# A change to a kernel

A Trainium2 kernel in Tile for eight cores. Each change is traced through the code before it is run; then its result is given, and at the end why.

## The inputs

From the reference program:

~~~python
kernel_name = 'mk_adaln_d2_jaxref_r4_6d753e'
~~~

The reference program's inputs, by name, type and shape, before any split over the cores:

~~~text
L0_attn_X: bfloat16 [2, 2048, 256]
L0_attn_W_q: bfloat16 [256, 256]
L0_attn_W_k: bfloat16 [256, 256]
L0_attn_W_v: bfloat16 [256, 256]
L0_attn_W_o: bfloat16 [256, 256]
L0_ffn_gate_w: bfloat16 [8, 256]
L0_ffn_expert_w: bfloat16 [8, 256, 256]
L0_c: bfloat16 [2, 256]
L0_wmod: bfloat16 [256, 1536]
L1_attn_key: bfloat16 [512, 4, 256]
L1_attn_value: bfloat16 [512, 4, 256]
L1_attn_u_w: bfloat16 [512, 256]
L1_attn_u_b: bfloat16 [512]
L1_attn_v_w: bfloat16 [512, 256]
L1_attn_v_b: bfloat16 [512]
L1_attn_o_w: bfloat16 [256, 512]
L1_attn_o_b: bfloat16 [256]
L1_attn_pos: bfloat16 [8, 511]
L1_attn_zero: bfloat16 [8, 1]
L1_attn_neg: bfloat16 [8, 511]
L1_ffn_ln_w: bfloat16 [256]
L1_ffn_Wg: bfloat16 [256, 8]
L1_ffn_bg: bfloat16 [8]
L1_ffn_W1a: bfloat16 [8, 256, 1024]
L1_ffn_b1a: bfloat16 [8, 1024]
L1_ffn_W1b: bfloat16 [8, 256, 1024]
L1_ffn_b1b: bfloat16 [8, 1024]
L1_ffn_W2: bfloat16 [8, 1024, 256]
L1_ffn_b2: bfloat16 [8, 256]
L1_c: bfloat16 [2, 256]
L1_wmod: bfloat16 [256, 1536]
~~~

## The kernel

This version passes the check below. Parts that the changes do not touch are left out, as marked.

~~~python
import contextlib
import numpy as np
import ml_dtypes
import concourse.bass as bass
import concourse.tile as tile
from concourse import mybir
from concourse.kernels.custom_comms.mesh import tile_mesh_allgather_device, tile_mesh_alltoall_device
F32 = mybir.dt.float32
BF = mybir.dt.bfloat16
AF = mybir.ActivationFunctionType
OP = mybir.AluOpType
AX = mybir.AxisListType
RG = [list(range(8))]
NPBF = ml_dtypes.bfloat16
# ... lines 15 to 21 left out
def _consts():
# ... lines 23 to 48 left out
    ident = np.eye(128, dtype=np.float32)
    tri = (np.arange(128)[None, :] >= np.arange(128)[:, None]).astype(np.float32)
    tri4 = np.concatenate([tri, tri], 1)
    ones = np.ones((128, 128), np.float32)
    zz = np.zeros((128, 128), np.float32)
    c128 = np.concatenate([ident, tri4, ones, zz, ident, zz], 1)
    sel = np.zeros((8, 8 * 128 + 512), np.float32)
    for e in range(8):
        sel[e, e * 128 : (e + 1) * 128] = 1.0
# ... lines 58 to 64 stand in the diff
    nc = tc.nc
    V, S, G, T = nc.vector, nc.scalar, nc.gpsimd, nc.tensor
    out = outs[0]
    perm_np, rope_np, c128_np, sel_np, rev_np, gd_np = _consts()
# ... lines 69 to 71 left out
    sel_d = nc.inline_tensor(sel_np.astype(NPBF), name="sel_c")
    gd_d = nc.inline_tensor(gd_np.astype(NPBF), name="gd_c")
    rev_d = nc.inline_tensor(rev_np[:, :16].copy(), name="rev_c")
    pid_d = nc.inline_tensor((np.arange(8) // 4).astype(np.float32).reshape(8, 1), name="pid_c")
# ... lines 76 to 82 stand in the diff
        ap = ea.enter_context(tc.sbuf_pool(name="ap", bufs=1))
        wa_ = ea.enter_context(tc.sbuf_pool(name="wka", bufs=2))
        def big(shape, dt=F32):
            return ps.tile(shape, dt, tag="S", name="psS")
        def gen(shape, dt=F32):
            return po.tile(shape, dt, tag="g", name="psG")
        def ld(eng, shape, src, name, dt=BF, pool=None):
            t = (pool or cp).tile(shape, dt, name=name)
            eng.dma_start(t[:], src)
            return t
        def bc(ap2, shape):
            return ap2.rearrange("p (a o) -> p a o", o=1).broadcast_to(shape)
        X = ins["L0_attn_X"]
        xb = X[bass.ds(pid // 4, 1)].rearrange("b (t p) d -> p (b t) d", p=128)
        def slot(tag, n=6144):
            return cp.tile([128, n], BF, tag=tag, name=tag)
        bh = slot("slot_bh", 8192)
        batch_x = bh[:, 0:4096].rearrange("p (a b) -> p a b", a=16)
        hT = bh[:, 4096:8192].rearrange("p (a b) -> p a b", a=2)
# ... lines 102 to 107 left out
        nc.sync.dma_start(batch_x[:, 0:4, :], xb[:, 0:4, :])
        for l in range(2):
            for b in range(2):
                nc.scalar.dma_start(cT[l][:, :, b : b + 1], ins[f"L{l}_c"][b].rearrange("(k p o) -> p k o", p=128, o=1))
        nc.gpsimd.dma_start(wm[0][:, :, 0:512], wmv[0][:, :, 0:512])
        c128 = ld(nc.sync, [128, 896], c128_d[:, :], "c128")
        wq = ld(nc.gpsimd, [64, 256], ins["L0_attn_W_q"][:, :], "wq", pool=ap)
# ... lines 115 to 120 stand in the diff
        for q in range(1, 4):
            nc.sync.dma_start(batch_x[:, 4 * q : 4 * q + 4, :], xb[:, 4 * q : 4 * q + 4, :])
            nc.sync.dma_start(rope[:, :, q * 512 : (q + 1) * 512], rope_d[:, :, q * 512 : (q + 1) * 512])
        nc.sync.dma_start(wm[0][:, :, 512:1536], wmv[0][:, :, 512:1536])
        nc.sync.dma_start(wm[1], wmv[1])
        xo = cp.tile([128, 2, 2, 256], BF, name="xo")
# ... lines 127 to 133 stand in the diff
        ew = wts[:, 0:4096].rearrange("p (e k h) -> p e k h", e=8, k=2)
        nc.sync.dma_start(ew, ins["L0_ffn_expert_w"].rearrange("e (k p) h -> p e k h", p=128))
        rev = ld(nc.sync, [128, 2, 8], rev_d[:, :].rearrange("p (a b) -> p a b", a=2), "rev", F32)
        uw = wts[:, 4096:5120].rearrange("p (k h) -> p k h", k=4)
        nc.sync.dma_start(uw, ins["L1_attn_u_w"].rearrange("(k p) h -> p k h", p=128))
        vw = wts[:, 5120:6144].rearrange("p (k h) -> p k h", k=4)
        nc.sync.dma_start(vw, ins["L1_attn_v_w"].rearrange("(k p) h -> p k h", p=128))
        ow = ld(nc.sync, [128, 2, 512], ins["L1_attn_o_w"].rearrange("(k p) h -> p k h", p=128), "ow", pool=ap)
# ... lines 142 to 152 left out
        b1 = ap.tile([128, 128], BF, name="b1")
# ... lines 154 to 156 left out
        w1a, w1b, w2 = [], [], []
        def load_expert(e, t):
            w1a.append(t[:, 0:2048].rearrange("p (k f) -> p k f", k=2))
            w1b.append(t[:, 2048:4096].rearrange("p (k f) -> p k f", k=2))
            w2.append(t[:, 4096:6144].rearrange("p (k f) -> p k f", k=8))
            nc.sync.dma_start(w1a[e], ins["L1_ffn_W1a"][e].rearrange("(k p) f -> p k f", p=128))
            nc.sync.dma_start(w1b[e], ins["L1_ffn_W1b"][e].rearrange("(k p) f -> p k f", p=128))
            nc.sync.dma_start(w2[e], ins["L1_ffn_W2"][e].rearrange("(k p) f -> p k f", p=128))
        ident = c128[:, 0:128]
        tri2 = c128[:, 128:384].rearrange("p (a b) -> p a b", a=2)
        ones = c128[:, 384:512]
        def idpad(k):
# ... lines 169 to 174 stand in the diff
        for l in range(2):
            th = ap.tile([128, 2, 2], F32, name=f"th{l}")
            S.activation(th[:], cT[l][:], AF.Tanh, scale=0.5)
            sf = ap.tile([128, 2, 2], F32, name=f"sf{l}")
            cf = ap.tile([128, 2, 2], F32, name=f"cf{l}")
            V.tensor_scalar(cf[:], cT[l][:], 0.5, None, OP.mult)
# ... lines 181 to 183 left out
            sl = ap.tile([128, 2, 2], BF, name=f"sl{l}")
            V.tensor_sub(sl[:], sf[:], sh[:])
            sil.append((sh, sl))
        modT = [cp.tile([128, 12, 2], F32, name=f"modT{l}") for l in range(2)]
# ... lines 188 to 211 left out
        ma = ap.tile([128, 4], F32, name="ma")
# ... lines 213 to 221 left out
        def ln_apply(dst, src, n, wkp, nm):
            st = wkp.tile([128, n, 6], F32, name=f"st{nm}")
            mv = wkp.tile([128, n, 2], F32, name=f"mv{nm}")
            rs = wkp.tile([128, n], F32, name=f"rs{nm}")
            for i in range(n):
                V.bn_stats(st[:, i, :], src[:, i, :])
                V.bn_aggr(mv[:, i, :], st[:, i, :])
            V.tensor_scalar(rs[:], mv[:, :, 1], 1e-5, None, OP.add)
            G.tensor_tensor(rs[:], rs[:], mhalf[:, 0:n], OP.pow)
            for i in range(n):
                V.tensor_scalar(dst[:, i, :], src[:, i, :], mv[:, i, 0:1], rs[:, i : i + 1], OP.subtract, OP.mult)
        qT = ap.tile([128, 2048], BF, name="qT")
# ... lines 234 to 259 stand in the diff
                pq = gen([128, 512])
# ... lines 261 to 355 stand in the diff
            n = len(blocks)
            c = dst.shape[-1]
            for i in range(0, n, 8):
                g = min(8, n - i)
                pt = gen([128, 8, c], BF)
                for q in range(g):
                    blk = blocks[i + q]
# ... lines 363 to 368 stand in the diff
        vwT = cp.tile([128, 8, 128], BF, name="vwT")
        owT = cp.tile([128, 8, 128], BF, name="owT")
        gwT = cp.tile([128, 2, 8], BF, name="gwT")
        rT = cp.tile([128, 10], F32, name="rT")
        rTh = cp.tile([128, 10], F32, name="rTh")
        b1T = cp.tile([128, 2, 8, 8], F32, name="b1T")
# ... lines 375 to 460 stand in the diff
            for b in range(2):
                V.scalar_tensor_tensor(junk[:], h[:, b, :], 1.0 / 256, h[:, b, :], OP.mult, OP.mult, accum_out=ss[:, b : b + 1])
            return ss
        def first_max(lg, nm):
            mx = wk.tile([128, 2], F32, name=f"mx{nm}")
            V.tensor_reduce(mx[:], lg[:], AX.X, OP.max)
            msk = wk.tile([128, 2, 8], F32, name=f"msk{nm}")
            V.tensor_tensor(msk[:], lg[:], bc(mx[:], [128, 2, 8]), OP.is_ge)
            V.tensor_mul(msk[:], msk[:], rev[:])
            m2 = wk.tile([128, 2], F32, name=f"m2{nm}")
            V.tensor_reduce(m2[:], msk[:], AX.X, OP.max)
# ... lines 472 to 493 stand in the diff
                    T.matmul(pl[:, b, :], lhsT=h2T[:, k, b * 128 : (b + 1) * 128], rhs=gwT[:, k, :], start=(k == 0), stop=(k == 1))
            lg = wk.tile([128, 2, 8], F32, name="lg0")
            V.tensor_copy(lg[:], pl[:])
# ... lines 497 to 529 stand in the diff
            V.tensor_scalar(r[:], r[:], 1e-8, None, OP.add)
            V.reciprocal(r[:], r[:])
# ... lines 532 to 538 stand in the diff
                for mp in range(2):
                    pu = gen([128, 2, 256])
                    th = wk.tile([128, 2, 256], BF, name="th")
                    av = wk.tile([128, 2, 256], BF, name="av")
                    for mm in range(2):
                        m = 2 * mp + mm
                        for k in range(2):
# ... lines 546 to 555 stand in the diff
                    m = 2 * mp + mm
                    v0, v1 = vT[:, m, 0:128], vT[:, m, 128:256]
                    T.matmul(py[:, mm, 0:128], lhsT=mixd[:, m, 0, :], rhs=v0, start=True, stop=False)
# ... lines 559 to 565 stand in the diff
                    T.matmul(pz[:, b, :], lhsT=uy[:, m, b * 128 : (b + 1) * 128], rhs=owT[:, 2 * m : 2 * m + 2, :], start=(m == 0), stop=False)
                T.matmul(pz[:, b, :], lhsT=ones[0:1, :], rhs=ob[:], start=False, stop=True)
# ... lines 568 to 573 stand in the diff
            V.tensor_scalar(r4[:], ms[:], float(np.finfo(np.float32).eps), None, OP.add)
            G.tensor_tensor(r4[:], r4[:], mhalf[:, 0:2], OP.pow)
# ... lines 576 to 582 stand in the diff
                    T.matmul(pl[:, b, :], lhsT=xmT[:, k, b * 128 : (b + 1) * 128], rhs=wg[:, k, :], start=(k == 0), stop=False)
                T.matmul(pl[:, b, :], lhsT=ones[0:1, :], rhs=bg[:], start=False, stop=True)
            lg = wk.tile([128, 2, 8], F32, name="lg")
            V.tensor_copy(lg[:], pl[:])
            m1, oh1 = first_max(lg, "b")
            lgm = wk.tile([128, 2, 8], F32, name="lgm")
# ... lines 589 to 598 stand in the diff
            V.tensor_tensor(oh1[:], oh1[:], bc(wa[:], [128, 2, 8]), OP.mult)
            V.tensor_tensor(oh2[:], oh2[:], bc(wb[:], [128, 2, 8]), OP.mult)
# ... lines 601 to 620 stand in the diff
                    for wi, w in enumerate((w1a[e], w1b[e])):
                        for k in range(2):
# ... lines 623 to 648 stand in the diff
~~~

## The check

Each version is built for the chip and then run in the instruction-level simulator with its race detector on. The run must end, and the outputs must be finite and agree with the reference within bounds. A version can fail by a data race, a semaphore race, a deadlock, NaN or inf, wrong values, a read of memory that it has not written, or a refusal by the build. The simulator fills memory that was never written with NaN and refuses most reads of bytes that still belong to an earlier tile. Tile gives a tile its slot at its first write; tiles of one tag take their slots in the order in which the code first writes them, while other ready work may be reordered; a deadlock over slots is found when the kernel is built.

## Change 1, to the kernel above

~~~diff
--- before.py
+++ after.py
@@ -58,7 +58,7 @@
         sel[e, 1024 + e * 64 : 1024 + (e + 1) * 64] = 1.0
     neg = -1e30 * (np.arange(128)[None, :] > np.arange(128)[:, None]).astype(np.float32)
     hsel = np.repeat(np.eye(4, dtype=np.float32), 32, 0)
-    gd = np.concatenate([neg, hsel], 1)
+    gd = np.concatenate([neg, neg.T, hsel], 1)
     rev = np.tile(8.0 - np.arange(8, dtype=np.float32), (128, 4))
     return perm, rope, c128, sel, rev, gd
 def kernel(tc, ins, outs):
@@ -76,7 +76,7 @@
     pid = nc.sync.partition_id()
     with contextlib.ExitStack() as es:
         cp = es.enter_context(tc.sbuf_pool(name="cp", bufs=1))
-        ps = es.enter_context(tc.psum_pool(name="ps", bufs=2))
+        ps = es.enter_context(tc.psum_pool(name="ps", bufs=4))
         po = es.enter_context(tc.psum_pool(name="po", bufs=3))
         wk = es.enter_context(tc.sbuf_pool(name="wkb", bufs=1))
         ea = contextlib.ExitStack()
@@ -115,6 +115,7 @@
         wkk = ld(nc.gpsimd, [64, 256], ins["L0_attn_W_k"][:, :], "wkk", pool=ap)
         wv = ld(nc.gpsimd, [64, 256], ins["L0_attn_W_v"][:, :], "wv", pool=ap)
         perm = ld(nc.sync, [64, 448], perm_d[:, :], "perm", pool=ap)
+        gd = ld(nc.gpsimd, [128, 260], gd_d[:, :], "gd", pool=ap)
         pidp = ap.tile([128, 1], F32, name="pidp")
         nc.sync.dma_start(pidp[:], pid_d[bass.ds(pid, 1), :].to_broadcast([128, 1]))
         nc.sync.dma_start(rope[:, :, 0:512], rope_d[:, :, 0:512])
@@ -127,7 +128,6 @@
         xr = X.rearrange("b (j r p) d -> r p j b d", j=2, r=8)
         for j in range(2):
             nc.sync.dma_start(xo[:, j], xr[bass.ds(pid, 1)][0, :, j])
-        gd = ld(nc.sync, [128, 132], gd_d[:, :], "gd", pool=ap)
         sel = ld(nc.sync, [8, 1536], sel_d[:, :], "sel")
         wo = ld(nc.sync, [128, 2, 256], ins["L0_attn_W_o"].rearrange("(k p) d -> p k d", p=128), "wo", pool=ap)
         gw = ld(nc.sync, [8, 256], ins["L0_ffn_gate_w"][:, :], "gw", pool=ap)
@@ -169,6 +169,8 @@
             return c128[:, 640 - 128 * k : 896 - 128 * k]
         half = cp.tile([128, 4], F32, name="half")
         V.memset(half[:], 0.5)
+        econ = cp.tile([128, 2], F32, name="econ")
+        V.memset(econ[:], float(np.e))
         mhalf = cp.tile([128, 4], F32, name="mhalf")
         V.memset(mhalf[:], -0.5)
         sil = []
@@ -234,26 +236,33 @@
         kTm = ap.tile([128, 4, 2048], BF, name="kTm")
         G.memset(kTm[:, :, 0:512], 0.0)
         fb = ap.tile([128, 8, 64], BF, name="fb")
-        nm = ap.tile([4, 2, 4], F32, name="nm")
+        nm = ap.tile([128, 2, 16, 4], F32, name="nm")
         va = ap.tile([128, 16, 4, 17], BF, name="va")
         G.memset(va[:, :, :, 16:17], 1.0)
         G.memset(kTm[:, :, 512:2048], 0.0)
         G.memset(fb[:], 0.0)
         snd = [cp.tile([128, 8, 64], BF, name=f"snd{j}") for j in range(2)]
         rcv = [cp.tile([128, 8, 64], BF, name=f"rcv{j}") for j in range(2)]
+        def ln_in(q):
+            xn = wa_.tile([128, 4, 256], BF, name="xn", bufs=2)
+            ln_apply(xn, batch_x[:, 4 * q : 4 * q + 4, :], 4, wa_, "a")
+            xns[q] = xn
+        pnorm = {}
         def stage_a(q):
             sl = slice(q * 512, (q + 1) * 512)
-            bx = batch_x[:, 4 * q : 4 * q + 4, :]
-            xn = wa_.tile([128, 4, 256], BF, name="xn", bufs=1)
-            ln_apply(xn, bx, 4, wa_, "a")
+            xn = xns[q]
+            pts = []
             for k in range(2):
                 pt = gen([128, 512], BF)
                 for i in range(4):
                     T.transpose(pt[:, i * 128 : (i + 1) * 128], xn[:, i, k * 128 : (k + 1) * 128], ident)
-                if q == 0 and k == 0:
-                    S.activation(hT[:, k, sl], pt[:], AF.Identity, bias=ma[:, k : k + 1], scale=ma[:, 2 + k : 3 + k])
+                pts.append(pt)
+            for k in range(2):
+                if q == 0:
+                    S.activation(hT[:, k, sl], pts[k][:], AF.Identity, bias=ma[:, k : k + 1], scale=ma[:, 2 + k : 3 + k])
                 else:
-                    V.tensor_scalar(hT[:, k, sl], pt[:], ma[:, 2 + k : 3 + k], ma[:, k : k + 1], OP.mult, OP.add)
+                    V.tensor_scalar(hT[:, k, sl], pts[k][:], ma[:, 2 + k : 3 + k], ma[:, k : k + 1], OP.mult, OP.add)
+            yield 1.8
             k1 = wa_.tile([128, 512], F32, name="k1", bufs=1)
             k2 = wa_.tile([128, 512], F32, name="k2", bufs=1)
             for r, dst in ((1, k1), (2, k2), (0, None)):
@@ -261,95 +270,126 @@
                 for k in range(2):
                     T.matmul(pq[:], lhsT=wqT[:, k, 128 * r : 128 * r + 128], rhs=hT[:, k, sl], start=(k == 0), stop=(k == 1))
                 V.tensor_mul(dst[:] if dst is not None else qT[:, sl], pq[:], rope[:, r, sl])
-            kc = wa_.tile([128, 512], BF, name="kc", bufs=2)
-            G.tensor_add(kc[:], k1[:], k2[:])
-            for h in range(4):
-                V.tensor_copy(kTm[32 * h : 32 * h + 32, h, sl], kc[32 * h : 32 * h + 32, :])
-            kcs.append(kc)
+                if r == 2:
+                    kc = wa_.tile([128, 512], BF, name="kc", bufs=2)
+                    G.tensor_add(kc[:], k1[:], k2[:])
+                yield 0.6
             pv = gen([128, 4, 64])
             for i in range(4):
                 t = 4 * q + i
                 for k in range(2):
                     T.matmul(pv[:, i, :], lhsT=hT[:, k, t * 128 : (t + 1) * 128], rhs=wqT[:, k, 384:448], start=(k == 0), stop=(k == 1))
-            V.tensor_copy(va[:, 4 * q : 4 * q + 4, :, 0:16], pv[:].rearrange("p i (h d) -> p i h d", h=4))
-            for i, src in enumerate((qT[:, sl], kc[:])):
+            if q == 0:
+                S.copy(va[:, 4 * q : 4 * q + 4, :, 0:16], pv[:].rearrange("p i (h d) -> p i h d", h=4))
+            else:
+                V.tensor_copy(va[:, 4 * q : 4 * q + 4, :, 0:16], pv[:].rearrange("p i (h d) -> p i h d", h=4))
+            for h in range(4):
+                V.tensor_copy(kTm[32 * h : 32 * h + 32, h, sl], kc[32 * h : 32 * h + 32, :])
+            ready_a.add(q)
+            if q < 3:
+                ln_in(q + 1)
+            sqs = []
+            for src in (qT[:, sl], kc[:]):
                 sq = wa_.tile([128, 512], BF, name="sq", bufs=2)
                 G.tensor_mul(sq[:], src, src)
-                pn = gen([4, 512])
-                T.matmul(pn[:], lhsT=gd[:, 128:132], rhs=sq[:], start=True, stop=True)
-                V.tensor_reduce(nm[:, i, q : q + 1], pn[:], AX.X, OP.max)
+                sqs.append(sq)
+            yield 2.6
+            pn = gen([128, 2, 4, 4])
+            for i in range(2):
+                for t in range(4):
+                    T.matmul(pn[:, i, t, :], lhsT=sqs[i][:, t * 128 : (t + 1) * 128], rhs=gd[:, 256:260], start=True, stop=True)
+            V.tensor_copy(nm[:, :, 4 * q : 4 * q + 4, :], pn[:])
+            yield 0.8
         def guard():
-            nx = ap.tile([4, 2], F32, name="nx")
-            V.tensor_reduce(nx[:], nm[:], AX.X, OP.max)
+            nx = ap.tile([128, 2, 4], BF, name="nx")
+            V.tensor_reduce(nx[:], nm[:].rearrange("p i t h -> p i h t"), AX.X, OP.max)
+            yield 0.6
+            pn = gen([4, 2, 128], BF)
+            for i in range(2):
+                T.transpose(pn[:, i, :], nx[:, i, :], ident)
+            n2 = ap.tile([4, 2], F32, name="n2")
+            V.tensor_reduce(n2[:], pn[:], AX.X, OP.max)
             npd = ap.tile([4, 1], BF, name="npd")
-            V.tensor_tensor(npd[:], nx[:, 0:1], nx[:, 1:2], OP.mult)
+            V.tensor_tensor(npd[:], n2[:, 0:1], n2[:, 1:2], OP.mult)
+            yield 1.2
             pn = gen([128, 1])
             T.matmul(pn[:], lhsT=ones[0:4, :], rhs=npd[:], start=True, stop=True)
             okf = ap.tile([128, 1], F32, name="okf")
             V.tensor_scalar(okf[:], pn[:], 2.0 * 16.0 * 3600.0, None, OP.is_le)
             flg = ap.tile([128, 1], mybir.dt.int32, name="flg")
             V.tensor_scalar(flg[:], okf[:], -1.0, 1.0, OP.mult, OP.add)
-            return flg
+            flags.append(flg)
+            yield 0.6
         def true_max(qc):
             mn = wa_.tile([128, 4, 4], BF, name="mn", bufs=1)
-            mc = wa_.tile([128, 2], F32, name="mc")
+            mc = wa_.tile([128, 5], F32, name="mc")
             pt = gen([4, 512], BF)
             for i in range(4):
                 qt = 4 * qc + i
                 for h in range(4):
-                    nch = qt // 8 + 1
+                    nch = qt // 4 + 1
                     for c in range(nch):
-                        nk = min(1024, (qt + 1) * 128 - 1024 * c)
-                        sp = big([128, 1024])
-                        last = c == nch - 1
-                        full = nk - 128 if last else nk
+                        nk = min(512, (qt + 1) * 128 - 512 * c)
+                        sp = big([128, 512])
+                        full = nk - 128 if c == nch - 1 else nk
                         qs = qT[:, qt * 128 : (qt + 1) * 128]
-                        for c0 in range(0, full, 512):
-                            n = min(512, full - c0)
-                            T.matmul(sp[:, c0 : c0 + n], lhsT=qs, rhs=kTm[:, h, 1024 * c + c0 : 1024 * c + c0 + n], start=True, stop=True)
-                        if last:
+                        if full:
+                            T.matmul(sp[:, 0:full], lhsT=qs, rhs=kTm[:, h, 512 * c : 512 * c + full], start=True, stop=True)
+                        if full < nk:
                             T.matmul(sp[:, full:nk], lhsT=qs, rhs=kTm[:, h, qt * 128 : (qt + 1) * 128], start=True, stop=False)
                             T.matmul(sp[:, full:nk], lhsT=ident, rhs=gd[:, 0:128], start=False, stop=True)
                         V.tensor_reduce(mc[:, c : c + 1], sp[:, 0:nk], AX.X, OP.max)
-                    if nch == 2:
-                        V.tensor_tensor(mc[:, 0:1], mc[:, 0:1], mc[:, 1:2], OP.max)
-                    V.tensor_scalar(mn[:, i, h : h + 1], mc[:, 0:1], -1.0, None, OP.mult)
+                    V.tensor_reduce(mc[:, 4:5], mc[:, 0:nch], AX.X, OP.max)
+                    V.tensor_scalar(mn[:, i, h : h + 1], mc[:, 4:5], -1.0, None, OP.mult)
                 T.transpose(pt[:, i * 128 : (i + 1) * 128], mn[:, i, :], ident)
             mT = wa_.tile([4, 512], BF, name="mTq", bufs=1)
             V.tensor_copy(mT[:], pt[:])
             return mT
-        def attn(qc, mT=None, dst=None):
-            if dst is None:
-                dst = snd[qc // 2]
-            o = po.tile([128, 4, 4, 17], F32, tag="o", name="psO", bufs=1)
-            first = True
-            for kt in range(4 * qc + 4):
-                q0 = max(kt, 4 * qc)
-                w = (4 * qc + 4 - q0) * 128
-                for hp in range(2):
-                    sp = big([128, 2, 512])
-                    for hh in range(2):
-                        h = 2 * hp + hh
-                        T.matmul(sp[:, hh, 0:w], lhsT=kTm[:, h, kt * 128 : (kt + 1) * 128],
-                                 rhs=qT[:, q0 * 128 : q0 * 128 + w], start=True, stop=(mT is None))
+        LAG = 2
+        def attn(chunks, mTs=None, dsts=None, done=None):
+            pend = []
+            o = {}
+            def pv(item):
+                qc, kt, h, q0, pT, first, last = item
+                if first:
+                    o[qc] = gen([128, 4, 4, 17]) if mTs else po.tile([128, 4, 4, 17], F32, tag="o", name="psO", bufs=1)
+                for qt in range(q0, 4 * qc + 4):
+                    T.matmul(o[qc][:, qt - 4 * qc, h, :], lhsT=pT[:, (qt - q0) * 128 : (qt - q0 + 1) * 128], rhs=va[:, kt, h, :],
+                             start=(first and qt == q0), stop=(kt == qt), skip_group_check=True)
+                if last:
+                    rc = wa_.tile([128, 4, 4], F32, name="rc")
+                    V.reciprocal(rc[:], o[qc][:, :, :, 16])
+                    dst = dsts[qc // 2]
+                    for i in range(4):
+                        V.tensor_tensor(dst[:, (qc % 2) * 4 + i, :].rearrange("p (h d) -> p h d", h=4), o[qc][:, i, :, 0:16],
+                                        bc(rc[:, i, :], [128, 4, 16]), OP.mult)
+                    if done:
+                        done(qc)
+            for qc in chunks:
+                yield ("need", qc)
+                mT = mTs(qc) if mTs else None
+                n = 4 * qc + 4
+                for kt in range(n):
+                    q0 = max(kt, 4 * qc)
+                    w = (4 * qc + 4 - q0) * 128
+                    for h in range(4):
+                        sp = big([128, 512])
+                        diag = kt >= 4 * qc
+                        if diag:
+                            T.matmul(sp[:, 0:128], lhsT=ident, rhs=gd[:, 128:256], start=True, stop=False, skip_group_check=True)
+                        T.matmul(sp[:, 0:w], lhsT=kTm[:, h, kt * 128 : (kt + 1) * 128], rhs=qT[:, q0 * 128 : q0 * 128 + w],
+                                 start=not diag, stop=(mT is None), skip_group_check=True)
                         if mT is not None:
-                            T.matmul(sp[:, hh, 0:w], lhsT=sel[0:4, h * 128 : (h + 1) * 128],
-                                     rhs=mT[:, 512 - w : 512], start=False, stop=True)
-                    pT = wa_.tile([128, 2, 512], BF, name="pT", bufs=6)
-                    S.activation(pT[:, :, 0:w], sp[:, :, 0:w], AF.Exp, scale=0.25)
-                    if kt >= 4 * qc:
-                        G.tensor_mul(pT[:, :, 0:128], pT[:, :, 0:128], tri2)
-                    for qt in range(q0, 4 * qc + 4):
-                        for hh in range(2):
-                            h = 2 * hp + hh
-                            T.matmul(o[:, qt - 4 * qc, h, :], lhsT=pT[:, hh, (qt - q0) * 128 : (qt - q0 + 1) * 128],
-                                     rhs=va[:, kt, h, :], start=first, stop=(kt == qt), skip_group_check=True)
-                            first = False
-            rc = wa_.tile([128, 4, 4], F32, name="rc")
-            V.reciprocal(rc[:], o[:, :, :, 16])
-            for i in range(4):
-                V.tensor_tensor(dst[:, (qc % 2) * 4 + i, :].rearrange("p (h d) -> p h d", h=4), o[:, i, :, 0:16],
-                                bc(rc[:, i, :], [128, 4, 16]), OP.mult)
+                            T.matmul(sp[:, 0:w], lhsT=sel[0:4, h * 128 : (h + 1) * 128], rhs=mT[:, 512 - w : 512], start=False, stop=True,
+                                     skip_group_check=True)
+                        pT = wa_.tile([128, 512], BF, name="pT", bufs=8)
+                        S.activation(pT[:, 0:w], sp[:, 0:w], AF.Exp, scale=0.25)
+                        pend.append((qc, kt, h, q0, pT, kt == 0 and h == 0, kt == n - 1 and h == 3))
+                        if len(pend) > LAG:
+                            pv(pend.pop(0))
+                        yield w / 1200.0 + 0.06
+            while pend:
+                pv(pend.pop(0))
         def exchange(j):
             tile_mesh_alltoall_device(tc, rcv[j][:], snd[j][:], replica_groups=RG)
         def tr_group(blocks, dst):
@@ -363,6 +403,7 @@
                     r = blk.shape[0]
                     T.transpose(pt[:, q, :], blk, ident[0:r, 0:r])
                 V.tensor_copy(dst[:, i : i + g, :], pt[:, 0:g, :])
+                yield 1.2
         woT = cp.tile([128, 4, 128], BF, name="woT")
         ewT = cp.tile([128, 32, 128], BF, name="ewT")
         uwT = cp.tile([128, 8, 128], BF, name="uwT")
@@ -375,86 +416,140 @@
         mixd = cp.tile([128, 4, 3, 128], BF, name="mixd")
         mbc = [cp.tile([128, 6, 2, 256], BF, name=f"mbc{l}") for l in range(2)]
         def prep_bcast(l, c):
+            dgs = []
+            for b in range(2):
+                for k in range(2):
+                    dg = wa_.tile([128, 128], BF, name="dg", bufs=8)
+                    G.tensor_scalar(dg[:], ident, modT[l][:, 2 * c + k, b : b + 1], 1.0, OP.mult, OP.mult)
+                    dgs.append(dg)
+            yield 1.8
             pg = gen([128, 2, 256])
             for b in range(2):
                 for k in range(2):
-                    dg = wa_.tile([128, 128], BF, name="dg", bufs=4)
-                    G.tensor_scalar(dg[:], ident, modT[l][:, 2 * c + k, b : b + 1], 1.0, OP.mult, OP.mult)
-                    T.matmul(pg[:, b, k * 128 : (k + 1) * 128], lhsT=ones, rhs=dg[:], start=True, stop=True)
+                    T.matmul(pg[:, b, k * 128 : (k + 1) * 128], lhsT=ones, rhs=dgs[2 * b + k][:], start=True, stop=True)
             V.tensor_copy(mbc[l][:, c], pg[:])
         def prep():
-            tr_group([wo[:, ke, kd * 128 : (kd + 1) * 128] for kd in range(2) for ke in range(2)], woT[:])
-            tr_group([gw[:, k * 128 : (k + 1) * 128] for k in range(2)], gwT[:])
+            yield from tr_group([wo[:, ke, kd * 128 : (kd + 1) * 128] for kd in range(2) for ke in range(2)], woT[:])
+            marks.add("p_wo")
+            yield from tr_group([gw[:, k * 128 : (k + 1) * 128] for k in range(2)], gwT[:])
             mods(0, 4, 12)
+            yield 1.5
+            for c in (2, 3, 4):
+                yield from prep_bcast(0, c)
+            marks.add("p_bc0")
+            yield from prep_bcast(0, 5)
+            marks.add("p_bc0b")
+            yield from tr_group([ew[:, e, kf, kh * 128 : (kh + 1) * 128] for e in range(8) for kh in range(2) for kf in range(2)], ewT[:])
+            marks.add("p_ew")
             mods(1, 0, 12)
-            for c in (2, 3, 4, 5):
-                prep_bcast(0, c)
-            tr_group([ew[:, e, kf, kh * 128 : (kh + 1) * 128] for e in range(8) for kh in range(2) for kf in range(2)], ewT[:])
-            tr_group([uw[:, m, kh * 128 : (kh + 1) * 128] for kh in range(2) for m in range(4)], uwT[:])
-            tr_group([vw[:, m, kh * 128 : (kh + 1) * 128] for kh in range(2) for m in range(4)], vwT[:])
-            tr_group([ow[:, me, kf * 128 : (kf + 1) * 128] for kf in range(4) for me in range(2)], owT[:])
-            for c in range(6):
-                prep_bcast(1, c)
+            yield 1.5
+            for c in (0, 1):
+                yield from prep_bcast(1, c)
+            marks.add("p_bc1")
+            yield from tr_group([vw[:, m, kh * 128 : (kh + 1) * 128] for kh in range(2) for m in range(4)], vwT[:])
+            yield from tr_group([uw[:, m, kh * 128 : (kh + 1) * 128] for kh in range(2) for m in range(4)], uwT[:])
             pt = gen([128, 10], BF)
             T.transpose(pt[:], rows[0:10, :], ident[0:10, 0:10])
             V.tensor_copy(rT[:], pt[:])
             V.tensor_scalar(rTh[:], rT[:], 0.5, None, OP.mult)
-            pt = gen([128, 128], BF)
-            T.transpose(pt[:], b1[:], ident)
-            V.tensor_copy(b1T[:].rearrange("p a b c -> p (a b c)"), pt[:])
+            marks.add("p_uv")
+            yield from prep_bcast(1, 2)
+            marks.add("p_bc1b")
             pc = gen([128, 4, 3])
             for m in range(4):
                 T.matmul(pc[:, m, :], lhsT=sel[:, 1024 + m * 128 : 1024 + (m + 1) * 128], rhs=zpn[:], start=True, stop=True)
             coef = ap.tile([128, 4, 3], F32, name="coef")
-            V.tensor_scalar(coef[:], pc[:], 0.25, None, OP.mult)
+            V.tensor_copy(coef[:], pc[:])
             for m in range(4):
                 for j in range(3):
                     G.tensor_scalar(mixd[:, m, j, :], ident, coef[:, m, j : j + 1], 1.0, OP.mult, OP.mult)
-        kcs = []
-        stage_a(0)
-        attn(0)
-        stage_a(1)
-        attn(1)
-        stage_a(2)
-        stage_a(3)
-        flg = guard()
-        unsafe = nc.values_load(flg[0:1, 0:1], min_val=0, max_val=1)
-        with tc.If(unsafe > 0):
-            for qc in range(4):
-                attn(qc, true_max(qc), None if qc < 2 else fb)
-        exchange(0)
-        load_expert(0, slot("slot_w0"))
-        load_expert(1, slot("slot_rope"))
-        load_expert(2, slot("slot_bh", 8192))
-        prep()
-        load_expert(3, slot("slot_wm"))
-        load_expert(4, slot("slot_wts"))
-        attn(2)
-        attn(3)
-        V.copy_predicated(snd[1][:].rearrange("p a b -> p (a b)"), flg[:].broadcast_to([128, 512]), fb[:].rearrange("p a b -> p (a b)"))
-        exchange(1)
-        ea.close()
-        bp = es.enter_context(tc.sbuf_pool(name="bp", bufs=1, reuse_waits="tile"))
-        for e in range(5, 8):
-            load_expert(e, bp.tile([128, 6144], BF, name=f"late{e}"))
+            yield 1.0
+            marks.add("p_mix")
+            yield from tr_group([ow[:, me, kf * 128 : (kf + 1) * 128] for kf in range(4) for me in range(2)], owT[:])
+            marks.add("p_ow")
+            for c in (3, 4, 5):
+                yield from prep_bcast(1, c)
+            pt = gen([128, 128], BF)
+            T.transpose(pt[:], b1[:], ident)
+            V.tensor_copy(b1T[:].rearrange("p a b c -> p (a b c)"), pt[:])
+        marks = set()
+        sides = []
+        clock = [0.0]
+        def step_side(sd):
+            g = sd[1]
+            try:
+                r = next(g)
+            except StopIteration:
+                sides.remove(sd)
+                return
+            if isinstance(r, str):
+                sd[2] = r
+            else:
+                sd[0] = clock[0] + r
+        def run_ready():
+            for sd in list(sides):
+                n = 0
+                while sd in sides and sd[0] <= clock[0] and n < 20:
+                    if sd[2] is not None:
+                        if sd[2] not in marks:
+                            break
+                        sd[2] = None
+                    step_side(sd)
+                    n += 1
+        def advance():
+            live = [sd for sd in sides if sd[2] is None or sd[2] in marks]
+            assert live, [sd[2] for sd in sides]
+            clock[0] = max(clock[0], min(sd[0] for sd in live))
+            run_ready()
+        def add_side(g, delay=0.0):
+            sides.append([clock[0] + delay, g, None])
+        def weave(main, hook=None):
+            for m in main:
+                if isinstance(m, tuple):
+                    while m[1] not in ready_a:
+                        advance()
+                else:
+                    clock[0] += m
+                    run_ready()
+                    if hook:
+                        hook()
+        def flush(key=None):
+            while sides and (key is None or key not in marks):
+                advance()
+        def load_some(items):
+            for e, tag, n in items:
+                load_expert(e, slot(tag, n))
+        ready_a = set()
+        xns = {}
+        flags = []
+        def front():
+            for q in range(1, 4):
+                yield from stage_a(q)
+            yield from guard()
+            load_some([(0, "slot_w0", 6144), (1, "slot_rope", 6144), (2, "slot_bh", 8192)])
+            marks.add("guard")
+        def prep_all():
+            yield "guard"
+            yield from prep()
+            load_some([(3, "slot_wm", 6144), (4, "slot_wts", 6144)])
+            marks.add("prep")
         def ln_mod(src, l, cs, nm):
             h = wk.tile([128, 2, 256], BF, name=f"h{nm}")
             ln_apply(h, src, 2, wk, "b")
             V.tensor_mul(h[:], h[:], mbc[l][:, cs + 1])
             V.tensor_add(h[:], h[:], mbc[l][:, cs])
             return h
-        def transp(h, nm, scale=None, bufs=1):
+        def evac(j, d, p):
+            if j == 0:
+                V.tensor_copy(d, p)
+            else:
+                S.copy(d, p)
+        def transp_pe(h):
             pt = gen([128, 2, 256], BF)
             for k in range(2):
                 for b in range(2):
                     T.transpose(pt[:, k, b * 128 : (b + 1) * 128], h[:, b, k * 128 : (k + 1) * 128], ident)
-            d = wk.tile([128, 2, 256], BF, name=nm, bufs=bufs)
-            if scale is None:
-                V.tensor_copy(d[:], pt[:])
-            else:
-                for k in range(2):
-                    V.tensor_scalar(d[:, k], pt[:, k], scale(k), None, OP.mult)
-            return d
+            return pt
         def meansq(h):
             ss = wk.tile([128, 2], F32, name="ss")
             junk = wk.tile([128, 256], BF, name="junk")
@@ -472,22 +567,32 @@
             oh = wk.tile([128, 2, 8], F32, name=f"oh{nm}")
             V.tensor_tensor(oh[:], rev[:], bc(m2[:], [128, 2, 8]), OP.is_equal)
             return mx, oh
-        def stage_c(j):
+        dres = {}
+        def chain(j):
             pt = gen([128, 2, 256], BF)
             for k in range(2):
                 for b in range(2):
                     T.transpose(pt[:, k, b * 128 : (b + 1) * 128], rcv[j][:, 4 * b + 2 * k : 4 * b + 2 * k + 2, :], ident)
             aT = wk.tile([128, 2, 256], BF, name="aT")
-            V.tensor_copy(aT[:], pt[:])
+            evac(j, aT[:], pt[:])
+            yield 1.0
+            if j == 0:
+                yield "p_wo"
             pj = gen([128, 2, 256])
             for b in range(2):
                 for k in range(2):
                     T.matmul(pj[:, b, :], lhsT=aT[:, k, b * 128 : (b + 1) * 128], rhs=woT[:, 2 * k : 2 * k + 2, :], start=(k == 0), stop=(k == 1))
+            if j == 0:
+                yield "p_bc0"
             x1 = wk.tile([128, 2, 256], F32, name="x1")
             V.tensor_mul(x1[:], pj[:], mbc[0][:, 2])
             V.tensor_add(x1[:], x1[:], xo[:, j])
             h2 = ln_mod(x1, 0, 3, "2")
-            h2T = transp(h2, "h2T")
+            yield 5.5
+            pt = transp_pe(h2)
+            h2T = wk.tile([128, 2, 256], BF, name="h2T")
+            evac(j, h2T[:], pt[:])
+            yield 1.0
             pl = gen([128, 2, 8])
             for b in range(2):
                 for k in range(2):
@@ -497,33 +602,46 @@
             _, oh = first_max(lg, "a")
             ohb = wk.tile([128, 2, 8], BF, name="ohb")
             V.tensor_copy(ohb[:], oh[:])
+            yield 2.0
             pm_ = gen([8, 256], BF)
             for b in range(2):
                 T.transpose(pm_[:, b * 128 : (b + 1) * 128], ohb[:, b, :], ident)
             mT = wk.tile([8, 256], BF, name="mT")
             V.tensor_copy(mT[:], pm_[:])
-            pf = po.tile([128, 2, 256], F32, tag="o", name="pf", bufs=1)
-            for e in range(8):
-                pb = gen([128, 256])
-                T.matmul(pb[:], lhsT=sel[:, e * 128 : (e + 1) * 128], rhs=mT[:], start=True, stop=True)
-                he = wk.tile([128, 2, 256], BF, name="he", bufs=3)
-                V.tensor_tensor(he[:], h2T[:], pb[:].rearrange("p (o f) -> p o f", o=1).broadcast_to([128, 2, 256]), OP.mult)
-                for b in range(2):
-                    for k in range(2):
-                        T.matmul(pf[:, b, :], lhsT=he[:, k, b * 128 : (b + 1) * 128], rhs=ewT[:, 4 * e + 2 * k : 4 * e + 2 * k + 2, :],
-                                 start=(e == 0 and k == 0 and b == 0), stop=False, skip_group_check=True)
+            yield 0.8
+            if j == 0:
+                yield "p_ew"
+            pf = gen([128, 2, 256])
+            pbs = {}
+            def pb_(e):
+                pbs[e] = gen([128, 256])
+                T.matmul(pbs[e][:], lhsT=sel[:, e * 128 : (e + 1) * 128], rhs=mT[:], start=True, stop=True)
+            hes = {}
+            pb_(0)
             for b in range(2):
                 for k in range(2):
-                    T.matmul(pf[:, b, :], lhsT=h2T[:, k, b * 128 : (b + 1) * 128], rhs=idpad(k), start=False, stop=(k == 1), skip_group_check=True)
+                    T.matmul(pf[:, b, :], lhsT=h2T[:, k, b * 128 : (b + 1) * 128], rhs=idpad(k), start=(b == 0 and k == 0), stop=False, skip_group_check=True)
+            yield 0.3
+            for e in range(9):
+                if e < 8:
+                    hes[e] = wk.tile([128, 2, 256], BF, name="he", bufs=3)
+                    V.tensor_tensor(hes[e][:], h2T[:], pbs[e][:].rearrange("p (o f) -> p o f", o=1).broadcast_to([128, 2, 256]), OP.mult)
+                if e < 7:
+                    pb_(e + 1)
+                if e > 0:
+                    for b in range(2):
+                        for k in range(2):
+                            T.matmul(pf[:, b, :], lhsT=hes[e - 1][:, k, b * 128 : (b + 1) * 128], rhs=ewT[:, 4 * (e - 1) + 2 * k : 4 * (e - 1) + 2 * k + 2, :],
+                                     start=False, stop=(e == 8 and k == 1), skip_group_check=True)
+                yield 0.75
             x2 = wk.tile([128, 2, 256], F32, name="x2")
+            if j == 0:
+                yield "p_bc0b"
             V.tensor_mul(x2[:], pf[:], mbc[0][:, 5])
             V.tensor_add(x2[:], x2[:], x1[:])
-            return x2
-        def stage_d(j, x2):
+            if j == 0:
+                yield "p_bc1"
             h3 = ln_mod(x2, 1, 0, "3")
-            base = wk.tile([128, 2, 256], F32, name="base")
-            G.tensor_mul(base[:], h3[:], mbc[1][:, 2])
-            G.tensor_add(base[:], base[:], x2[:])
             ms = meansq(h3)
             r = wk.tile([128, 2], F32, name="r3")
             G.tensor_tensor(r[:], ms[:], half[:, 0:2], OP.pow)
@@ -532,7 +650,19 @@
             xq = wk.tile([128, 2, 256], BF, name="xq")
             for b in range(2):
                 V.tensor_scalar(xq[:, b, :], h3[:, b, :], r[:, b : b + 1], None, OP.mult)
-            xqT = transp(xq, "xqT")
+            base = wk.tile([128, 2, 256], F32, name="base")
+            if j == 0:
+                yield 3.0
+                yield "p_bc1b"
+            G.tensor_mul(base[:], h3[:], mbc[1][:, 2])
+            G.tensor_add(base[:], base[:], x2[:])
+            yield 5.0 if j == 0 else 8.0
+            pt = transp_pe(xq)
+            xqT = wk.tile([128, 2, 256], BF, name="xqT")
+            evac(j, xqT[:], pt[:])
+            yield 1.0
+            if j == 0:
+                yield "p_uv"
             uT = wk.tile([128, 4, 256], BF, name="uT", bufs=1)
             vT = wk.tile([128, 4, 256], BF, name="vT", bufs=1)
             for (dst, wT, boff) in ((vT, vwT, 4), (uT, uwT, 0)):
@@ -546,10 +676,17 @@
                             T.matmul(pu[:, mm, :], lhsT=wT[:, 4 * k + m, :], rhs=xqT[:, k, :], start=(k == 0), stop=(k == 1))
                     for mm in range(2):
                         m = 2 * mp + mm
-                        S.activation(th[:, mm, :], pu[:, mm, :], AF.Tanh, bias=rTh[:, boff + m : boff + m + 1], scale=0.5)
-                        V.tensor_scalar(av[:, mm, :], pu[:, mm, :], rT[:, boff + m : boff + m + 1], None, OP.add)
-                    V.scalar_tensor_tensor(dst[:, 2 * mp : 2 * mp + 2, :], th[:], 1.0, av[:], OP.add, OP.mult)
+                        if j == 0:
+                            S.activation(th[:, mm, :], pu[:, mm, :], AF.Tanh, bias=rTh[:, boff + m : boff + m + 1], scale=0.5)
+                            V.tensor_scalar(av[:, mm, :], pu[:, mm, :], rT[:, boff + m : boff + m + 1], None, OP.add)
+                        else:
+                            S.activation(dst[:, m, :], pu[:, mm, :], AF.Silu, bias=rT[:, boff + m : boff + m + 1])
+                    if j == 0:
+                        V.scalar_tensor_tensor(dst[:, 2 * mp : 2 * mp + 2, :], th[:], 1.0, av[:], OP.add, OP.mult)
+                    yield 1.0
             uy = wk.tile([128, 4, 256], BF, name="uy", bufs=1)
+            if j == 0:
+                yield "p_mix"
             for mp in range(2):
                 py = gen([128, 2, 256])
                 for mm in range(2):
@@ -559,7 +696,11 @@
                     T.matmul(py[:, mm, 0:128], lhsT=mixd[:, m, 2, :], rhs=v1, start=False, stop=True)
                     T.matmul(py[:, mm, 128:256], lhsT=mixd[:, m, 0, :], rhs=v1, start=True, stop=False)
                     T.matmul(py[:, mm, 128:256], lhsT=mixd[:, m, 1, :], rhs=v0, start=False, stop=True)
-                V.tensor_tensor(uy[:, 2 * mp : 2 * mp + 2, :], uT[:, 2 * mp : 2 * mp + 2, :], py[:], OP.mult)
+                V.scalar_tensor_tensor(uy[:, 2 * mp : 2 * mp + 2, :], py[:], 0.25 if j == 0 else 1.0, uT[:, 2 * mp : 2 * mp + 2, :], OP.mult, OP.mult)
+                yield 0.6
+            yield 0.6
+            if j == 0:
+                yield "p_ow"
             pz = gen([128, 2, 256])
             for b in range(2):
                 for m in range(4):
@@ -568,6 +709,8 @@
             x3 = wk.tile([128, 2, 256], F32, name="x3", bufs=2)
             V.tensor_mul(x3[:], pz[:], mbc[1][:, 2])
             V.tensor_add(x3[:], x3[:], base[:])
+            if j == 0:
+                yield "prep"
             h4 = ln_mod(x3, 1, 3, "4")
             ms = meansq(h4)
             r4 = wk.tile([128, 2], F32, name="r4")
@@ -576,7 +719,17 @@
             xn = wk.tile([128, 2, 256], BF, name="xnm")
             for b in range(2):
                 V.tensor_scalar(xn[:, b, :], h4[:, b, :], r4[:, b : b + 1], None, OP.mult)
-            xmT = transp(xn, "xmT", bufs=2, scale=lambda k: rT[:, 8 + k : 9 + k])
+            yield 8.5
+            pt = transp_pe(xn)
+            xmT = wk.tile([128, 2, 256], BF, name="xmT", bufs=2)
+            for k in range(2):
+                if j == 0:
+                    V.tensor_scalar(xmT[:, k], pt[:, k], rT[:, 8 + k : 9 + k], None, OP.mult)
+                else:
+                    S.mul(xmT[:, k], pt[:, k], rT[:, 8 + k : 9 + k])
+            dres[j] = [x3, xmT, None, None]
+            marks.add(f"xm{j}")
+            yield 1.2
             pl = gen([128, 2, 8])
             for b in range(2):
                 for k in range(2):
@@ -589,10 +742,11 @@
             V.scalar_tensor_tensor(lgm[:], oh1[:], -1e30, lg[:], OP.mult, OP.add)
             m2, oh2 = first_max(lgm, "c")
             df = wk.tile([128, 2], F32, name="df")
-            V.tensor_sub(df[:], m1[:], m2[:])
+            V.tensor_sub(df[:], m2[:], m1[:])
             wa = wk.tile([128, 2], F32, name="wa")
-            S.activation(wa[:], df[:], AF.Tanh, scale=0.5)
-            V.tensor_scalar(wa[:], wa[:], 1.0, 0.5, OP.add, OP.mult)
+            G.tensor_tensor(wa[:], econ[:], df[:], OP.pow)
+            V.tensor_scalar(wa[:], wa[:], 1.0, None, OP.add)
+            V.reciprocal(wa[:], wa[:])
             wb = wk.tile([128, 2], F32, name="wb")
             V.tensor_scalar(wb[:], wa[:], -1.0, 1.0, OP.mult, OP.add)
             we = wk.tile([128, 2, 8], F32, name="we", bufs=2)
@@ -601,20 +755,36 @@
             V.tensor_add(we[:], oh1[:], oh2[:])
             web = wk.tile([128, 2, 8], BF, name="web")
             V.tensor_copy(web[:], we[:])
+            yield 5.5
             pm_ = gen([8, 256], BF)
             for b in range(2):
                 T.transpose(pm_[:, b * 128 : (b + 1) * 128], web[:, b, :], ident)
             weT = wk.tile([8, 256], BF, name="weT")
             V.tensor_copy(weT[:], pm_[:])
+            yield 0.8
             pa = gen([128, 2, 256])
             for b in range(2):
                 T.matmul(pa[:, b, :], lhsT=weT[:, b * 128 : (b + 1) * 128], rhs=b2[:], start=True, stop=True)
             acc = wk.tile([128, 2, 256], F32, name="acc", bufs=2)
-            V.tensor_copy(acc[:], pa[:])
-            return x3, xmT, we, acc
-        def moe(j, x3, xmT, we, acc):
+            evac(j, acc[:], pa[:])
+            dres[j][2] = we
+            dres[j][3] = acc
+            marks.add(f"acc{j}")
+        def moe(j):
+            x3, xmT, _, _ = dres[j]
+            hhs, pys = {}, {}
+            def second(e, n):
+                if n == 0:
+                    pys[e] = po.tile([128, 2, 256], F32, tag="o", name="psY", bufs=1)
+                b, f0 = n // 4, 2 * (n % 4)
+                for f in (f0, f0 + 1):
+                    T.matmul(pys[e][:, b, :], lhsT=hhs[e][:, f, b * 128 : (b + 1) * 128], rhs=w2[e][:, f, :], start=(f == 0), stop=(f == 7))
+                if n == 7:
+                    we, acc = dres[j][2], dres[j][3]
+                    for b in range(2):
+                        V.scalar_tensor_tensor(acc[:, b, :], pys[e][:, b, :], we[:, b, e : e + 1], acc[:, b, :], OP.mult, OP.add)
             for e in range(8):
-                hh = bp.tile([128, 8, 256], BF, name="hh", bufs=2)
+                hhs[e] = bp.tile([128, 8, 256], BF, name="hh", bufs=2)
                 for f in range(8):
                     fs = slice(f * 128, (f + 1) * 128)
                     pab = big([128, 2, 256])
@@ -623,26 +793,66 @@
                             T.matmul(pab[:, wi, :], lhsT=w[:, k, fs], rhs=xmT[:, k, :], start=(k == 0), stop=(k == 1))
                     sa = bp.tile([128, 256], BF, name="sa", bufs=3)
                     S.activation(sa[:], pab[:, 0, :], AF.Silu, bias=b1T[:, 0, e, f : f + 1])
-                    V.scalar_tensor_tensor(hh[:, f, :], pab[:, 1, :], b1T[:, 1, e, f : f + 1], sa[:], OP.add, OP.mult)
-                py = gen([128, 2, 256])
-                for b in range(2):
-                    for f in range(8):
-                        T.matmul(py[:, b, :], lhsT=hh[:, f, b * 128 : (b + 1) * 128], rhs=w2[e][:, f, :], start=(f == 0), stop=(f == 7))
-                for b in range(2):
-                    V.scalar_tensor_tensor(acc[:, b, :], py[:, b, :], we[:, b, e : e + 1], acc[:, b, :], OP.mult, OP.add)
+                    V.scalar_tensor_tensor(hhs[e][:, f, :], pab[:, 1, :], b1T[:, 1, e, f : f + 1], sa[:], OP.add, OP.mult)
+                    if e > 0:
+                        if f == 0 and f"acc{j}" not in marks:
+                            yield f"acc{j}"
+                        second(e - 1, f)
+                    yield 0.79
+            yield "last"
+            for n in range(8):
+                second(7, n)
+        ov = out.rearrange("b (j r p) d -> p b j r d", j=2, r=8)
+        def emit(j):
+            x3, _, _, acc = dres[j]
             x4 = bp.tile([128, 2, 256], BF, name="x4")
             V.tensor_mul(acc[:], acc[:], mbc[1][:, 5])
             V.tensor_add(x4[:], acc[:], x3[:])
-            return x4
-        ov = out.rearrange("b (j r p) d -> p b j r d", j=2, r=8)
-        def emit(j, x4):
             ev = bp.tile([128, 8, 2, 256], BF, name="ev")
             tile_mesh_allgather_device(tc, ev[:].rearrange("p r b d -> p r (b d)"), x4[:].rearrange("p b d -> p (b d)"), "R p f -> S p R f", replica_groups=RG)
             for b in range(2):
                 nc.sync.dma_start(ov[:, b, j], ev[:, :, b, :])
-        d0 = stage_d(0, stage_c(0))
-        d1 = stage_d(1, stage_c(1))
-        x4 = moe(0, *d0)
-        emit(0, x4)
-        x4 = moe(1, *d1)
-        emit(1, x4)
+        def weave_moe(j):
+            for m in moe(j):
+                if isinstance(m, str):
+                    if m != "last":
+                        while m not in marks:
+                            advance()
+                    continue
+                clock[0] += m
+                run_ready()
+        E_ = mybir.EngineType
+        with tc.manual_schedule(engines={E_.PE, E_.Activation, E_.DVE}):
+            ln_in(0)
+            for _ in stage_a(0):
+                pass
+            add_side(front())
+            add_side(prep_all())
+            state = {"done": set(), "if": False}
+            def hook():
+                if state["if"] or "guard" not in marks or 1 not in state["done"]:
+                    return
+                state["if"] = True
+                unsafe = nc.values_load(flags[0][0:1, 0:1], min_val=0, max_val=1)
+                with tc.If(unsafe > 0):
+                    for qc in range(4):
+                        for _ in attn([qc], true_max, [snd[0], fb]):
+                            pass
+                exchange(0)
+                add_side(chain(0), 5.0)
+            weave(attn(range(4), None, snd, state["done"].add), hook)
+            assert state["if"]
+            V.copy_predicated(snd[1][:].rearrange("p a b -> p (a b)"), flags[0][:].broadcast_to([128, 512]), fb[:].rearrange("p a b -> p (a b)"))
+            exchange(1)
+            flush("prep")
+            ea.close()
+            bp = es.enter_context(tc.sbuf_pool(name="bp", bufs=1, reuse_waits="tile"))
+            for e in range(5, 8):
+                load_expert(e, bp.tile([128, 6144], BF, name=f"late{e}"))
+            flush("xm0")
+            add_side(chain(1), 6.0)
+            weave_moe(0)
+            flush("xm1")
+            emit(0)
+            weave_moe(1)
+            emit(1)
~~~

### Trace

1. The hunks in order.
 - `gd` widens to 260 columns: `neg`, `neg.T`, `hsel`. Its load moves to the gpsimd queue, earlier.
 - `ps` goes from 2 to 4 buffers.
 - `econ` is added and `nm` becomes `[128,2,16,4]`.
 - `stage_a` becomes a generator, with `ln_in`, `xn` at two buffers and two `pts` at once.
 - `guard` is rebuilt with a transpose. `true_max` uses 512-wide chunks. `attn` uses one-bank `sp`, an additive mask, `pT` at 8 buffers and a lag of 2.
 - `tr_group`, `prep_bcast` and `prep` yield and set marks. `weave`, `flush` and `advance` order the emission.
 - `stage_c` and `stage_d` become `chain(j)`, with Silu for j=1 and a `pow` gate. `moe` defers its second matmul and its `py` moves to tag `o`.
 - The main body runs under `manual_schedule` for PE, Activation and DVE.

2. PSUM space. Before: `[128,2,512]` fp32 is 2 banks × 2, plus g 3 and o 1, which is 8. After: `big([128,512])` and `big([128,2,256])` are 1 bank each × 4, plus 3 and 1, which is 8. The attention output in tag g is 4·4·17·4 = 1088 B, below the 2 KiB bank.

3. SBUF growth per partition. `xn` +2048, `dg` +1024, `nm` about +480, `gd` +256, small tiles under 100. `pT` goes from 6×2048 = 12288 to 8×1024 = 8192, −4096. The net is slightly negative.

4. Is the mask oriented correctly? `neg[p,f]` is −1e30 for f>p, so `neg.T` masks p>f. In `attn` the rows of `sp` are keys and the columns queries, and `lhsT=ident, rhs=gd[:, 128:256]` gives out[key, query] = −1e30 for key>query. Exp of −2.5e29 is 0, finite. `true_max` has queries on rows and uses `gd[:, 0:128]`, also right.

5. Do the diagonal's accumulate bits work? At qc=0, kt=0, w=512: the ident matmul with `start=True` covers columns 0:128, and the score matmul has `start=False` over 0:512. The Trainium skill's PSUM page says the first flag clears bits over the whole 2 KiB bank and quadrants, after which a matmul without it adds where the bit is set and overwrites where clear. Columns 0:128 add and 128:512 overwrite. At kt=3, w=128, everything adds. Off the diagonal `start=True` covers all of w. The score is complete in each case.

6. `o[qc]`: only kt=0, h=0, qt=4qc starts. The other 15 head and query blocks find clear bits and overwrite, then accumulate. `pf` works likewise: `start=(b == 0 and k == 0)` with `idpad(0)` clears the bank, b=1 overwrites, and e=8, k=1 stops.

7. Slots of tag g under fixed order: can three held tiles leave a fourth first write waiting on a later instruction? In `chain`, tiles alive across a yield are `pj` (while awaiting `p_bc0`), and `pf` with one `pbs[e+1]`. `stage_a` holds two `pts`, but with no yield between their writes and reads. `chain(0)` is added only by the hook, after `"guard"` is marked, so no `stage_a` runs beside it. Beside `pf` and `pb`, the printed parts of `prep` take one tile at a time: `pt` in `tr_group`, `pg`, `pc`. That makes three. `mods(1, 0, 12)` may run there and its body is left out; no guess is made.

8. Tag o: `o[0]` is read by the final `tensor_tensor` inside `pv` before `o[1]` is first written, as `pv` goes in order. In the If, output tiles come from `gen` because the main `o[2]` may still be alive. Two outer `pT` tiles are also pending at that point; the inner attention holds at most 3, so 5 of 8. Slots come from a free pool, so the two held ones need not be revisited.

9. Emission order of marks. `stage_a(1)` is ready at about 4.6 on the clock. Guard falls at about 29, within qc=2, which spans about 18 to 39, so the hook fires and `assert state["if"]` holds. `1` enters `done` when its last `pv` runs, early in qc=2. `snd[0]` is complete before the If rewrites it, and `exchange(0)` follows.

10. Reads against producers in `chain(0)`: `woT` by `p_wo`; `gwT` and `mbc[0]` 2–4 by `p_bc0`, 5 by `p_bc0b`; `ewT` by `p_ew`; `mbc[1]` 0,1 by `p_bc1`, 2 by `p_bc1b`, 3 and 4 by `prep`; `uwT`, `vwT`, `rT`, `rTh` by `p_uv`; `mixd` by `p_mix`; `owT` by `p_ow`. Chain 1 starts after `flush("xm0")`, which follows `prep`. Each read follows its write in emission order, so Tile tracks the dependency.

11. Reused weight slots. Experts 0–2 load after `guard()`, hence after all reads of `rope`, `batch_x` and `hT`. Experts 3 and 4 load after `prep`, past both `mods` calls and every reader of `ew`, `uw`, `vw`. The append order 0..7 holds. `ea.close()` follows the last `attn` and `prep`, and the other users of `ap` and `wa_` too.

12. `guard` values. `pn[:, i, t, :]` is [token, head] from lhsT = `sq` tokens and rhs `hsel`; `nm[:, :, 4q:4q+4, :]` fills all 16 tiles. The reduce over t gives `[128,2,4]`; the transpose gives `[4,128]` in bf16, matching `nx`; the max over tokens gives `n2`. `nx` is a bf16 reduce output, but the operation is max, so nothing is accumulated. Rounding only nudges a loose threshold.

13. `true_max` shapes: qt=0 gives nch=1, nk=128, full=0, with the first matmul skipped. qt=7 gives nch=2 and in c=1 nk=512, full=384. qt=15 gives nch=4. Column 4 of `mc` holds the result, and columns 0..nch−1 are written first.

14. Arithmetic of the two halves. j=0 forms 2·silu in `uT` and `vT`, and 0.25 is applied at `uy`; j=1 uses Silu and 1.0; `coef` loses its 0.25. These agree. The gate 1/(1+e^(m2−m1)) equals the earlier sigmoid, with exponent ≤ 0. `econ` is SBUF on Pool, which is legal. `S.mul` and `S.copy` read PSUM, legal for ScalarE, and write SBUF.

15. `moe`: `hh` has two buffers; `hhs[2]` is first written after `second(0, 7)` in e=1. `pys[1]` is first written at e=2, f=0, after the `acc` update of `pys[0]`. `acc`, `we`, `xmT` and `x3` have two buffers, so chain 1 does not wait on `moe(0)`. The wait for `acc0` calls `advance` on a side that needs nothing from `moe`.

16. Weighing. No fault follows from the printed lines. The riskiest new access is the diagonal `start=False` score matmul over partly fresh columns, closed by the bank-wide clear in step 5. Next is the three-tile load on tag g beside `pf`, closed for the visible code in step 7. Left over are the unseen `mods` body and builder rules on the bf16 max. The forecast is a pass.

Verdict before the run: it passes the check (chance of passing: 73 in 100).

### Result

The version deadlocked.

~~~text
concourse.bass_interp.DeadlockException: Deadlock detected!
Tile slot_wm_4582 (needed by I-4583, InstDMACopy from kernel.py::162) is waiting for a slot of tag 'slot_wm' (without tag= or offset=, a tile's tag is its name) of pool 'cp' (bufs=1); all of that tag's slots are held by slot_wm_116.
Tile slot_wts_4586 (needed by I-4587, InstDMACopy from kernel.py::162) is waiting for a slot of tag 'slot_wts' (without tag= or offset=, a tile's tag is its name) of pool 'cp' (bufs=1); all of that tag's slots are held by slot_wts_117.
Tile pT_1289 (needed by I-1167, BassTileConditionalBlock from kernel.py::837) is waiting for a slot of tag 'pT' (without tag= or offset=, a tile's tag is its name) of pool 'wka' (bufs=8); only 2 of that tag's slots are held (by pT_1121, pT_1129), but this control-flow block can't start until as many are free as its body uses.
If the tiles on a line above must be live at the same time, raise bufs= for their tag or give some of them another tag.
Core 0, ins I-3365, InstRemoteDMABroadcastHostgenTriggerAnt from custom_comms/mesh.py::144 deadlocked waiting for instruction I-1424, InstTensorTensor from kernel.py::364 to complete in instruction I-3365
Core 0, ins I-3365, InstRemoteDMABroadcastHostgenTriggerAnt from custom_comms/mesh.py::144 deadlocked waiting for instruction I-1879, InstTensorTensor from kernel.py::364 to complete in instruction I-3365
Core 0, ins I-3366, InstRemoteWaitInc from custom_comms/mesh.py::156 deadlocked waiting for instruction I-3365, InstRemoteDMABroadcastHostgenTrig
~~~

## Trying a fix

Step 8 counts five of eight `pT` slots, but the message says that the If block starts only when as many are free as its body uses. `pT_1121` and `pT_1129` are the two pending tiles of `LAG = 2`; the body rotates through all eight. Their `pv` reads stand behind the block. The inner attention needs its own tag.

~~~diff
--- before.py
+++ after.py
@@ -383,5 +383,5 @@
                             T.matmul(sp[:, 0:w], lhsT=sel[0:4, h * 128 : (h + 1) * 128], rhs=mT[:, 512 - w : 512], start=False, stop=True,
                                      skip_group_check=True)
-                        pT = wa_.tile([128, 512], BF, name="pT", bufs=8)
+                        pT = wa_.tile([128, 512], BF, tag="pTi" if mTs else "pT", name="pT", bufs=3 if mTs else 5)
                         S.activation(pT[:, 0:w], sp[:, 0:w], AF.Exp, scale=0.25)
                         pend.append((qc, kt, h, q0, pT, kt == 0 and h == 0, kt == n - 1 and h == 3))
~~~

The block then asks only for three `pTi` slots, which nothing outside it holds, so the two pending outer tiles no longer block it. Each stream has at most three tiles live, within 3 and 5, and the total stays 8 × 1024 bytes. Tags `g`, `S` and `rc` hold nothing past a yield there in the printed lines. The waits for `slot_wm` and `slot_wts` should clear as followers. A later fault in the weave, hidden until now, is the main risk. Chance of passing: 72 in 100.

The patched version passed the check.

The run confirms that a separate tag ends the deadlock, and that the waits for `slot_wm` and `slot_wts` were followers; the patched version was not run on a chip. The patch cures the fault and gives up depth: the main loop's `pT` ring falls from 8 to 5. "asks only for three `pTi` slots" is too narrow: the body also takes slots of `g`, `S`, `mn`, `mc`, `mTq` and `rc`.

## Why change 1 failed

The message states the rule that decides the case: a control-flow block starts only when each tag whose slots its body takes anew has as many free slots as its body takes. The count goes by what the body uses up to `bufs`, not by what it holds live at one moment. Before the change the If stood between whole `attn` calls, and each call before it had emitted the last read of its `pT` tiles before the block.

On a chip. The build stops while the instructions are being ordered, so no program exists and nothing reaches a chip.

The trace in hindsight. Step 8 went wrong. It counted "the inner attention holds at most 3, so 5 of 8" and added that "the two held ones need not be revisited". That assumes the inner tiles take slots one by one, as in straight code. The printed lines showed the hazard: `hook()` runs between yields of the outer `attn`, and both loops share one tag.

Step 9 followed the hook only to the rewriting of `snd[0]` and `exchange(0)`, not to the tiles still alive across it. Step 3's byte count does not answer a count of slots. Step 16's "No fault follows from the printed lines" is false for the same reason. It ranked the mask and tag g first; neither was the fault.

To carry over. When a conditional block is moved into the middle of a software-pipelined loop, list the tiles that are live across it with consumers after it, and check that each tag whose slots its body takes anew still has as many free slots as the body takes in all, up to that tag's `bufs`. A count of the tiles live together is not enough: here at most 3 were, 6 slots were free, and the block still could not start.
